# Gated linear recurrence, rotary cross-attention and quantized feed-forward layer

A Trainium2 kernel in raw Bass, and a series of changes to it. Each change is traced through the code, then its result is given.

The kernel takes 16 sequences of 256 tokens as `G` = 8 groups of `T` = 512 tokens, and every engine runs its own `Fori(0, G)` loop over the groups. Stage A computes the recurrence with its gate and down projection and makes keys, values and queries; stage B is the rotary cross attention; stage C is the three-layer feed-forward part. PE writes PSUM through `bankV` and three rings: `ringA` has one slot, `bankA`, while `ringB` and `ringC` have two slots each; `wait_free` holds PE until all earlier contents of a slot are released, and `wait_full` holds a reader until the slot is filled. ScalarE and VectorE empty the banks, Pool turns the per-token statistics into factors and does the rotation, and SP moves tiles and stacks the bf16 parts through the DRAM tensor `scr`. All order between engines comes from counting semaphores, awaited inside the loops at `g * per + k`.

## The inputs

The reference program's inputs, by name, type and shape:

~~~text
x: float32 [16, 256, 256]
ctx_1024: float32 [16, 256, 256]
mask_BxS2_if1: int32 [16, 256]
L0_attn_w_gate: float32 [512, 256]
L0_attn_w_down: float32 [256, 512]
L0_attn_w_a: float32 [256, 256]
L0_attn_w_i: float32 [256, 256]
L0_attn_w_v: float32 [256, 256]
L0_attn_decay_bias: float32 [256]
L0_attn_g_pre: float32 [256]
L0_attn_g_post: float32 [256]
L0_xattn_Wq: float32 [256, 256]
L0_xattn_bq: float32 [256]
L0_xattn_Wk: float32 [256, 256]
L0_xattn_bk: float32 [256]
L0_xattn_Wv: float32 [256, 256]
L0_xattn_bv: float32 [256]
L0_xattn_Wo: float32 [256, 256]
L0_xattn_bo: float32 [256]
L0_ffn_k0: bool [512, 1024]
L0_ffn_k1: bool [1024, 1024]
L0_ffn_k2: bool [1024, 256]
L0_ffn_s0: float32 []
L0_ffn_s1: float32 []
L0_ffn_s2: float32 []
~~~

## The kernel

This version passes the check below. Parts that the changes do not touch are left out, as marked.

~~~python
from contextlib import ExitStack
import numpy as np
import concourse.bass as bass
from concourse import mybir
F32 = mybir.dt.float32
BF16 = mybir.dt.bfloat16
F16 = mybir.dt.float16
U8 = mybir.dt.uint8
I32 = mybir.dt.int32
ALU = mybir.AluOpType
ACT = mybir.ActivationFunctionType
AX = mybir.AxisListType
RADD = bass.bass_isa.ReduceOp.add
P = 128
NB, S, D = 16, 256, 256
H, DH = 16, 16
F_GATE = 512
F_FFN = 1024
CHUNK = 64
T = 512
G = NB * S // T
NT = T // P
CT = D // P
SEQS = T // S
HG = 4
NHG = H // HG
VW = 32
PARTS_Q = (0, 0, 1, 0, 2, 1)
PARTS_K = (0, 1, 0, 2, 0, 1)
R_MASK = len(PARTS_Q) * DH
R_MAX = R_MASK + 1
K_SCORE = R_MASK + 1
K_SHIFTED = R_MASK + 3
ROUND = 12582912.0
NEG = -3.3895313892515355e38
U_SCALE = 1e10
W1_SCALE = 1.0 / 16.0
A_ITEMS = (
# ... lines 39 to 45 left out
    + [("down", p, 1) for p in range(2)]
    + [("x1T", c, 1) for c in range(CT)]
    + [("kv", t, 1) for t in range(NT)]
    + [("q", p, 1) for p in range(2)]
    + [("krT", c, 1) for c in range(CT)]
    + [("qrT", c, 1) for c in range(CT)]
)
B_ITEMS = (
    [("score", u, 1) for u in range(NT * NHG)]
    + [("maxT", 0, 1)]
    + [("shifted", u, 1) for u in range(2 * SEQS * NHG)]
    + [("oTok", t, 1) for t in range(NT)]
    + [("oT", 0, 1), ("wo", 0, 1), ("x2T", 0, 1)]
)
C_ITEMS = (
    [("l0", m, 1) for m in range(F_FFN // P)]
    + [("l1", m, 1) for m in range(F_FFN // P)]
    + [("l2", p, 1) for p in range(2)]
)
class Count:
    def __init__(self, sem, per):
        self.sem, self.per = sem, per
    def wait(self, eng, g, k, then=None):
        eng.wait_ge(self.sem, g * self.per + k)
        if then is not None:
            then()
class Ring:
    def __init__(self, items, slots, full, free):
        assert len(items) % slots == 0
        self.where, n_full, n_free = {}, [0] * slots, [0] * slots
        self.readers = {(name, k): readers for name, k, readers in items}
        for n, (name, k, readers) in enumerate(items):
            s = n % slots
            self.where[(name, k)] = (s, n_full[s], n_free[s])
            n_full[s] += 1
            n_free[s] += readers
        self.full = [Count(x, n) for x, n in zip(full, n_full)]
        self.free = [Count(x, n) for x, n in zip(free, n_free)]
    def slot(self, name, k=0):
        return self.where[(name, k)][0]
    def wait_free(self, pe, g, name, k=0, then=None):
        s, _, freed = self.where[(name, k)]
        self.free[s].wait(pe, g, freed, then)
    def wait_full(self, eng, g, name, k=0, then=None):
        s, filled, _ = self.where[(name, k)]
        self.full[s].wait(eng, g, filled + 1, then)
    def wait_released(self, eng, g, name, k=0, then=None):
        s, _, freed = self.where[(name, k)]
        self.free[s].wait(eng, g, freed + self.readers[(name, k)], then)
    def fill(self, ins, name, k=0):
        ins.then_inc(self.full[self.slot(name, k)].sem, 1)
    def release(self, ins, name, k=0):
        ins.then_inc(self.free[self.slot(name, k)].sem, 1)
def build(nc, A, out):
    with ExitStack() as ctx:
        def sb(name, shape, dt):
            return ctx.enter_context(nc.sbuf_tensor(name, shape, dt))
        def sem(name):
            return ctx.enter_context(nc.semaphore(name))
        def count(name, per):
            return Count(sem(name), per)
        bankA = ctx.enter_context(nc.psum_tensor("bankA", [P, 512], F32))
        bankV = ctx.enter_context(nc.psum_tensor("bankV", [P, 512], F32))
        slotB = [ctx.enter_context(nc.psum_tensor(f"slotB{i}", [P, 1024], F32)) for i in range(2)]
        slotC = [ctx.enter_context(nc.psum_tensor(f"slotC{i}", [P, 512], F32)) for i in range(2)]
        w_iva = sb("w_iva", [P, CT, 3 * D], BF16)
        w_gate = sb("w_gate", [P, CT, F_GATE], BF16)
        w_down = sb("w_down", [P, F_GATE // P, D], BF16)
        w_kv = sb("w_kv", [P, CT, 2 * D], F32)
        w_q = sb("w_q", [P, CT, D], F32)
# ... lines 116 to 146 left out
        xb = x1
        x1T = iv[:, :, :].rearrange("p n d -> p (n d)").rearrange("p (c t) -> p c t", t=T)
        cT = sb("cT", [P, CT, T], F32)
        kb, kt1, kt2 = (b[:, :, :].rearrange("p c t -> p (c t)").rearrange("p (n d) -> p n d", n=NT)
                        for b in (av, sq, rec))
        qb, qt1, qt2 = ya, iv, xg
        part01 = sg[:, 2:4, :].rearrange("p n f -> p (n f)").bitcast(BF16)\
            .rearrange("p (i c t) -> p i c t", i=2, t=T)
        part = [part01[:, 0], part01[:, 1], xqT]
        rest = sg[:, 0:2, :]
        v_aug = sb("v_aug", [P, NT, H, VW], F32)
        q_st = sb("q_st", [P, H, T], BF16)
        k_st = sb("k_st", [P, H, T], BF16)
        st = sb("st", [P, 24, NT], F32)
        bn = sb("bn", [P, NT, 6], F32)
        mv = sb("mv", [P, NT, 2], F32)
        rstd = sb("rstd", [P, NT], F32)
        idle = sb("idle", [P, 66], F32)
        junk = sb("junk", [P, D], BF16)
        nmax = sb("nmax", [P, P], F32)
        m_hi = sb("m_hi", [NT * H, P], BF16)
        m_lo = sb("m_lo", [NT * H, P], BF16)
        pr = [sb(f"pr{i}", [P, 2, HG, S], F32) for i in range(2)]
        oS = sb("oS", [P, NHG, T], F32)
        rden = sb("rden", [P, NT, H], F32)
        oN = sb("oN", [P, NT, D], F32)
        oT = oS[:, 0:CT, :]
        x2 = sb("x2", [P, NT, D], F32)
# ... lines 175 to 196 left out
        scr = nc.dram_tensor("scr", [2, 3, D, T], BF16).ap()
        mscr = nc.dram_tensor("mscr", [NB * S], BF16).ap()
        w_in = sem("w_in")
        prep = sem("prep")
        prep_sum = sem("prep_sum")
        consts = sem("consts")
        m_out = sem("m_out")
        ready = sem("ready")
        ringA = Ring(A_ITEMS, 1, [sem("a_full")], [sem("a_free")])
        ringB = Ring(B_ITEMS, 2, [sem("b_full0"), sem("b_full1")], [sem("b_free0"), sem("b_free1")])
        ringC = Ring(C_ITEMS, 2, [sem("c_full0"), sem("c_full1")], [sem("c_free0"), sem("c_free1")])
        x_in = count("x_in", 16)
        c_in = count("c_in", 16)
        ssq1 = count("ssq1", NT)
        mx1 = count("mx1", 1)
        sc1 = count("sc1", 1)
        q1 = count("q1", NT)
        ig_s = count("ig_s", NT)
        sq_s = count("sq_s", 1)
        rec_s = count("rec_s", CT * SEQS)
        ssq2 = count("ssq2", NT)
        mx2 = count("mx2", 1)
        sc2 = count("sc2", 1)
        q2 = count("q2", NT)
        mx3 = count("mx3", 1)
        sc3 = count("sc3", 1)
        q3 = count("q3", NT)
        mv_s = count("mv_s", 1)
        rstd_s = count("rstd_s", 1)
        x1_s = count("x1_s", NT)
        xb_s = count("xb_s", 1)
        kb_s = count("kb_s", NT)
        kr_s = count("kr_s", 1)
        qr_s = count("qr_s", 1)
        hi_s = count("hi_s", 2 * CT)
        ml_s = count("ml_s", 2)
        parts_out = count("parts_out", 2 * 3 * 16)
        st_in = count("st_in", (len(PARTS_Q) + len(PARTS_K) + 1) * 16)
        pv_done = count("pv_done", SEQS * NHG)
        pv_free = count("pv_free", SEQS * NHG)
        mhi_s = count("mhi_s", 1)
        max_in = count("max_in", 2 * NT * 16)
        mv2_s = count("mv2_s", 1)
        rstd2_s = count("rstd2_s", 1)
        x2_s = count("x2_s", NT)
        xh_s = count("xh_s", 1)
        h0h_s = count("h0h_s", F_FFN // P)
        h1h_s = count("h1h_s", F_FFN // P)
        mv3_s = count("mv3_s", 1)
        rstd3_s = count("rstd3_s", 1)
        y_s = count("y_s", NT)
        out_s = count("out_s", 16)
        dA = sem("dA")
        dB = sem("dB")
        dC = sem("dC")
        aA = sem("aA")
        pA = sem("pA")
        pB = sem("pB")
        pC = sem("pC")
        N_WIN = 16 * 15
        x_v = A["x"].rearrange("(n p) d -> p n d", p=P)
        cT_v = A["ctxT"].rearrange("(c p) t -> p c t", p=P)
        out_v = out.rearrange("(n p) d -> p n d", p=P)
        block = ctx.enter_context(nc.Block())
        @block.sync
        def _(sp):
            def load(dst, src):
                sp.dma_start(dst, src).then_inc(w_in, 16)
            for i, name in enumerate(("waT", "wiT", "wvT")):
                load(w5[:, SPLIT5[i]:SPLIT5[i + 1]].rearrange("p (k n) -> p k n", n=D),
                     A[name].rearrange("(k p) n -> p k n", p=P))
            load(w5[:, SPLIT5[3]:SPLIT5[4]].rearrange("p (k n) -> p k n", n=F_GATE),
                 A["wgT"].rearrange("(k p) n -> p k n", p=P))
            load(w5[:, SPLIT5[4]:SPLIT5[5]].rearrange("p (k n) -> p k n", n=D),
                 A["wdT"].rearrange("(k p) n -> p k n", p=P))
            load(mask_s, A["mask"])
            load(svec[:, :], A["svec"])
            load(k0_8, A["k0"].rearrange("(k p) n -> p k n", p=P))
            load(k1_8, A["k1"].rearrange("(k p) n -> p k n", p=P))
            load(k2_8, A["k2"].rearrange("(k p) n -> p k n", p=P))
            load(rows[:, :, :], A["rows"])
            load(rope[:, :, :, :], A["rope"])
            load(dbias[:, :], A["dbias"])
            load(w_kv[:, :, :], A["wkvT"].rearrange("(k p) n -> p k n", p=P))
            sp.dma_start(w_q[:, :, :], A["wqT"].rearrange("(k p) n -> p k n", p=P)).then_inc(w_in, 16)
            sp.dma_start(w_o[:, :, :], A["woT"].rearrange("(k p) n -> p k n", p=P)).then_inc(w_in, 16)
            def load_x(g):
                tile, token = sp.snap(g * NT), sp.snap(g * T)
                x_free, c_free = (sp.snap(g * c.per) for c in (x1_s, kb_s))
                sp.wait_ge(x1_s.sem, x_free)
                sp.dma_start(x[:, :, :], x_v[:, bass.ds(tile, NT), :]).then_inc(x_in.sem, 16)
                sp.wait_ge(kb_s.sem, c_free)
                sp.dma_start(cT[:, :, :], cT_v[:, :, bass.ds(token, T)]).then_inc(c_in.sem, 16)
            def stack(g, n):
                if n == 0:
                    pv_done.wait(sp, g, 0)
                ml_s.wait(sp, g, n + 1)
                for i in range(3):
                    sp.dma_start(scr[n, i].rearrange("(c p) t -> p c t", p=P), part[i][:, :, :])\
                        .then_inc(parts_out.sem, 16)
                if n == 0:
                    sp.dma_start(k_st[R_MASK:R_MASK + 1, :, :],
                                 mscr[bass.ds(g * T, T)].rearrange("(o t) -> o t", o=1)
                                 .unsqueeze(1).broadcast_to([1, H, T])).then_inc(st_in.sem, 16)
                parts_out.wait(sp, g, 3 * 16 * (n + 1))
                dst, which = ((k_st, PARTS_K), (q_st, PARTS_Q))[n]
                for s, i in enumerate(which):
                    sp.dma_start(dst[DH * s:DH * (s + 1), :, :],
                                 scr[n, i].rearrange("(h d) t -> d h t", d=DH)).then_inc(st_in.sem, 16)
            def store(g):
                tile, full = sp.snap(g * NT), sp.snap(g * y_s.per + NT)
                sp.wait_ge(y_s.sem, full)
                sp.dma_start(out_v[:, bass.ds(tile, NT), :], y[:, :, :]).then_inc(out_s.sem, 16)
            sp.wait_ge(ready, 1)
            sp.dma_start(mscr.rearrange("(b s) -> b s", s=S), mneg).then_inc(m_out, 16)
            sp.wait_ge(m_out, 16)
            with sp.Fori(0, G) as g:
                load_x(g)
                stack(g, 0)
                stack(g, 1)
                store(g)
            sp.wait_ge(out_s.sem, G * 16)
        @block.gpsimd
        def _(pool):
            pool.memset(ident[:, :], 0.0).then_inc(consts, 1)
            pool.memset(cst[:, 0:1], -ROUND)
            pool.memset(cst[:, 1:2], 1.0)
            pool.memset(half4[:, :], -0.5)
            pool.memset(one4[:, :], -1.0)
            pool.memset(restart[:, :, :], 0.0)
            pool.memset(nmax[:, :], 0.0)
            pool.memset(idle[:, :], 0.0)
            pool.memset(v_aug[:, :, :, :], 1.0)
            pool.wait_ge(consts, 1)
            pool.affine_select(out=ident[:, :], in_=ident[:, :], compare_op=ALU.not_equal, fill=1.0,
                               base=0, pattern=[[-1, P]], channel_multiplier=1).then_inc(consts, 1)
            pool.wait_ge(prep, 5)
            pool.partition_all_reduce(wstat[:, 1, :], wstat[:, 0, :], P, RADD).then_inc(prep_sum, 1)
            pool.wait_ge(prep, 17)
            pool.partition_all_reduce(wstat[:, 4, :], wstat[:, 3, :], P, RADD).then_inc(prep_sum, 1)
            pool.wait_ge(w_in, 16 * 16)
            def spare():
                spares[0] = spares[0] % 64 + 1
                pool.tensor_tensor(idle[:, spares[0]:spares[0] + 1], idle[:, 0:1], idle[:, 0:1], ALU.add)
            spares = [0]
            N_PA, N_PB, N_PC = 19, 2, 2
            k = {"A": 0, "B": 0, "C": 0}
            def link(g, stage, ins):
                s, n = {"A": (pA, N_PA), "B": (pB, N_PB), "C": (pC, N_PC)}[stage]
                ins.then_inc(s, 1)
                k[stage] += 1
                pool.wait_ge(s, g * n + k[stage])
                spare()
            def inv_root(g, stage, dst, src, scale, eps):
                link(g, stage, pool.tensor_scalar(dst, src, scale, eps, ALU.mult, ALU.add))
                link(g, stage, pool.tensor_tensor(dst, dst, half4[:, :], ALU.pow))
            def factors(g, ssq, mx, base, scales):
                n, xs, rc, c = (st[:, base + i, :] for i in range(4))
                if ssq is None:
                    link(g, "A", pool.tensor_scalar(xs, mx, 1e-5, None, ALU.max))
                else:
                    inv_root(g, "A", n, ssq, 1.0 / D, 1e-6)
                    link(g, "A", pool.tensor_tensor(xs, n, mx, ALU.mult))
                    link(g, "A", pool.tensor_scalar(xs, xs, 1e-5, None, ALU.max))
                for i, j in enumerate(scales):
                    pool.tensor_scalar(st[:, base + 4 + i, :], xs, wsk[:, j:j + 1], None, ALU.mult)
                link(g, "A", pool.tensor_tensor(rc, xs, one4[:, :], ALU.pow))
                if ssq is not None:
                    link(g, "A", pool.tensor_tensor(rc, rc, n, ALU.mult))
                return pool.tensor_scalar(c, rc, 127.0, None, ALU.mult)
            def a_stats1(g):
                ssq1.wait(pool, g, NT, then=spare)
                mx1.wait(pool, g, 1, then=spare)
                factors(g, st[:, 0, :], st[:, 1, :], 2, (0, 1, 2)).then_inc(sc1.sem, 1)
            def a_stats2(g):
                ssq2.wait(pool, g, NT, then=spare)
                mx2.wait(pool, g, 1, then=spare)
                factors(g, st[:, 9, :], st[:, 10, :], 11, (3,)).then_inc(sc2.sem, 1)
            def a_stats3(g):
                mx3.wait(pool, g, 1, then=spare)
                factors(g, None, st[:, 16, :], 17, (4,)).then_inc(sc3.sem, 1)
            def a_norm(g):
                mv_s.wait(pool, g, 1, then=spare)
                link(g, "A", pool.tensor_scalar(rstd[:, :], mv[:, :, 1], 1.0, 1e-5, ALU.mult, ALU.add))
                pool.tensor_tensor(rstd[:, :], rstd[:, :], half4[:, :], ALU.pow).then_inc(rstd_s.sem, 1)
            def a_bias(g):
                ringA.wait_full(pool, g, "x1T", CT - 1, then=spare)
                pool.tensor_tensor(xb[:, :, :], x1[:, :, :],
                                   bo.unsqueeze(1).broadcast_to([P, NT, D]), ALU.add).then_inc(xb_s.sem, 1)
            def rotate(g, b, t1, t2):
                for n in range(NT):
                    cos = rope[:, 0, n % 2, :].unsqueeze(1).broadcast_to([P, H, DH])
                    bh = b[:, n, :].rearrange("p (h d) -> p h d", d=DH)
                    pool.tensor_tensor(t1[:, n, :].rearrange("p (h d) -> p h d", d=DH), bh, cos, ALU.mult)
                    for e in range(2):
                        sin = rope[:, 1, n % 2, e::2].unsqueeze(1).broadcast_to([P, H, DH // 2])
                        o = t2[:, n, :].rearrange("p (h d) -> p h d", d=DH)
                        ins = pool.tensor_tensor(o[:, :, e::2], bh[:, :, 1 - e::2], sin, ALU.mult)
                link(g, "A", ins)
                return pool.tensor_tensor(t1[:, :, :], t1[:, :, :], t2[:, :, :], ALU.add)
            def a_rotate_k(g):
                kb_s.wait(pool, g, NT, then=spare)
                rotate(g, kb, kt1, kt2).then_inc(kr_s.sem, 1)
            def a_rotate_q(g):
                ringA.wait_released(pool, g, "q", 1, then=spare)
                rotate(g, qb, qt1, qt2).then_inc(qr_s.sem, 1)
            def a_parts(g, n):
                ringA.wait_released(pool, g, ("krT", "qrT")[n], CT - 1, then=spare)
                if n:
                    parts_out.wait(pool, g, 3 * 16, then=spare)
                link(g, "A", pool.tensor_copy(part[1][:, :, :], rest[:, :, :]))
                pool.tensor_tensor(part[2][:, :, :], rest[:, :, :], part[1][:, :, :], ALU.subtract)\
                    .then_inc(ml_s.sem, 1)
            def b_norm(g):
                mv2_s.wait(pool, g, 1, then=spare)
                link(g, "B", pool.tensor_scalar(rstd2[:, :], mv2[:, :, 1], 1.0, 1e-5, ALU.mult, ALU.add))
                link(g, "B", pool.tensor_tensor(rstd2[:, :], rstd2[:, :], half4[:, :], ALU.pow))
                pool.tensor_copy(rstd2[:, :], rstd2[:, :]).then_inc(rstd2_s.sem, 1)
            def c_norm(g):
                mv3_s.wait(pool, g, 1, then=spare)
                link(g, "C", pool.tensor_scalar(rstd3[:, :], mv3[:, :, 1], 1.0, 1e-5, ALU.mult, ALU.add))
                link(g, "C", pool.tensor_tensor(rstd3[:, :], rstd3[:, :], half4[:, :], ALU.pow))
                pool.tensor_copy(rstd3[:, :], rstd3[:, :]).then_inc(rstd3_s.sem, 1)
            with pool.Fori(0, G) as g:
                k.update(A=0, B=0, C=0)
                a_stats1(g)
                a_stats2(g)
                a_stats3(g)
                a_norm(g)
# ... lines 426 to 431 left out
                c_norm(g)
                assert (k["A"], k["B"], k["C"]) == (N_PA, N_PB, N_PC), k
        @block.scalar
        def _(act):
            N_AA = 1
# ... lines 437 to 439 left out
            def link(g, ins):
                ins.then_inc(aA, 1)
                k["A"] += 1
                act.wait_ge(aA, g * N_AA + k["A"])
            def a_squares1(g):
                x_in.wait(act, g, 16)
                for n in range(NT):
                    ssq1.wait(act, g, n)
                    act.activation(junk[:, :], x[:, n, :], ACT.Square, accum_out=st[:, 0, n:n + 1])\
                       .then_inc(ssq1.sem, 1)
            def a_unround(g, name, c, dst):
                ringA.wait_full(act, g, name, c)
                ringA.release(act.activation(dst, bankA[:, :], ACT.Identity, bias=neg_round), name, c)
# ... lines 453 to 464 left out
            def a_decay(g):
                for c in range(CT):
                    ringA.wait_full(act, g, "aT", c)
                    ins = act.activation(av[:, c, :], bankA[:, :], ACT.Sigmoid, bias=dbias[:, c:c + 1])
                    ringA.release(ins, "aT", c)
                ringA.wait_released(act, g, "aT", CT - 1)
                link(g, act.activation(sq[:, :, :], av[:, :, :], ACT.Square))
                act.activation(sq[:, :, :], sq[:, :, :], ACT.Sqrt, scale=-1.0, bias=one1).then_inc(sq_s.sem, 1)
            def a_squares2(g):
                for p in range(2):
                    ringA.wait_full(act, g, "rec", p)
                    for e in range(2):
                        n = 2 * p + e
                        ssq2.wait(act, g, n)
                        ins = act.activation(junk[:, :], bankA[:, D * e:D * e + D], ACT.Square,
                                             accum_out=st[:, 9, n:n + 1])
                        ins.then_inc(ssq2.sem, 1)
            def a_silu(g):
                sc2.wait(act, g, 1)
                for n in range(NT):
                    ringA.wait_full(act, g, "gate", n)
                    ins = act.activation(sg[:, n, :], bankA[:, :], ACT.Silu, scale=st[:, 15, n:n + 1])
                    ringA.release(ins, "gate", n)
            def a_x1T(g):
                for c in range(CT):
                    ringA.wait_full(act, g, "x1T", c)
                    ringA.release(act.activation(x1T[:, c, :], bankA[:, :], ACT.Copy), "x1T", c)
            def a_first_part(g, n):
                parts_out.wait(act, g, 3 * 16 * n)
                for c in range(CT):
                    ringA.wait_full(act, g, ("krT", "qrT")[n], c)
                    act.activation(part[0][:, c, :], bankA[:, :], ACT.Copy).then_inc(hi_s.sem, 1)
            def b_max_rows(g):
                max_in.wait(act, g, 0)
                ringB.wait_full(act, g, "maxT")
                act.activation(m_hi[:, :], slotB[ringB.slot("maxT")][0:NT * H, 0:P], ACT.Copy)\
                   .then_inc(mhi_s.sem, 1)
                mhi_s.wait(act, g, 1)
                ringB.wait_released(act, g, "maxT")
                for r, m in ((R_MAX, m_hi), (R_MAX + 1, m_lo)):
                    for n in range(NT):
                        act.dma_start(q_st[r:r + 1, :, n * P:(n + 1) * P], m[n * H:(n + 1) * H, :])\
                           .then_inc(max_in.sem, 16)
            def b_exp(g):
                for i in range(SEQS * NHG):
                    pv_done.wait(act, g, max(i - 1, 0))
                    for c in range(2):
                        ringB.wait_full(act, g, "shifted", 2 * i + c)
# ... lines 513 to 519 left out
            def b_values(g, i):
                pv_done.wait(act, g, i + 1)
                b, hg = divmod(i, NHG)
                act.activation(oS[:, hg, b * S:(b + 1) * S], bankV[:, 0:S], ACT.Copy).then_inc(pv_free.sem, 1)
            def b_oT(g):
                ringB.wait_full(act, g, "oT")
                ringB.release(act.activation(oT[:, :, :].rearrange("p c t -> p (c t)"),
                                             slotB[ringB.slot("oT")][:, :], ACT.Copy), "oT")
            def b_xh(g):
                ringB.wait_full(act, g, "x2T")
                act.activation(xh[:, :, :].rearrange("p c t -> p (c t)"),
                               slotB[ringB.slot("x2T")][:, :], ACT.Copy).then_inc(xh_s.sem, 1)
            def c_first_part(g, name, m, dst, done):
                ringC.wait_full(act, g, name, m)
                act.activation(dst[:, m, :], slotC[ringC.slot(name, m)][:, :], ACT.Relu).then_inc(done.sem, 1)
            with act.Fori(0, G) as g:
                k.update(A=0)
# ... lines 537 to 560 left out
        def _(pe):
# ... lines 562 to 564 left out
            def a_transpose(g, name, c, src):
                ringA.wait_free(pe, g, name, c)
                for n in range(NT):
                    ins = pe.transpose(bankA[:, n * P:(n + 1) * P], src[:, n, c * P:(c + 1) * P], ident[:, :])
                ringA.fill(ins, name, c)
            def a_project(g, name, k, out_cols, w, cols, xT, tiles):
                ringA.wait_free(pe, g, name, k)
                kt = xT.shape[1]
                for i, n in enumerate(tiles):
                    for c in range(kt):
                        ins = pe.matmul(bankA[:, i * out_cols:(i + 1) * out_cols],
                                        xT[:, c, n * P:(n + 1) * P], w[:, c, cols[0]:cols[1]],
                                        start=c == 0, stop=c == kt - 1)
                ringA.fill(ins, name, k)
# ... lines 579 to 592 left out
            def a_recurrence(g):
                rec_s.wait(pe, g, CT * SEQS)
                for p in range(2):
                    ringA.wait_free(pe, g, "rec", p)
                    for e in range(2):
                        for c in range(CT):
                            n = 2 * p + e
                            ins = pe.transpose(bankA[:, e * D + c * P:e * D + (c + 1) * P],
                                               rec[:, c, n * P:(n + 1) * P], ident[:, :])
                    ringA.fill(ins, "rec", p)
# ... lines 603 to 615 left out
            def a_qkv(g):
                x1_s.wait(pe, g, NT)
                for c in range(CT):
                    a_transpose(g, "x1T", c, x1)
                c_in.wait(pe, g, 16)
                for n in range(NT):
                    a_project(g, "kv", n, 2 * D, w_kv, (0, 2 * D), cT, [n])
                ringA.wait_released(pe, g, "x1T", CT - 1)
                for p in range(2):
                    a_project(g, "q", p, D, w_q, (0, D), x1T, [2 * p, 2 * p + 1])
# ... lines 626 to 631 left out
            def b_scores(g):
                st_in.wait(pe, g, st_in.per)
                for n in range(NT):
                    b = n // 2
# ... lines 636 to 644 left out
            def b_max_transpose(g):
                for un in (NT * NHG - 2, NT * NHG - 1):
                    ringB.wait_released(pe, g, "score", un)
                ringB.wait_free(pe, g, "maxT")
                ins = pe.transpose(slotB[ringB.slot("maxT")][:, 0:P], nmax[:, :], ident[:, :])
                ringB.fill(ins, "maxT")
# ... lines 651 to 661 left out
            def b_weighted(g, i):
                b, hg = divmod(i, NHG)
                pv_free.wait(pe, g, i)
                for c in range(2):
                    ringB.wait_released(pe, g, "shifted", 2 * i + c)
                    for j in range(HG):
                        ins = pe.matmul(bankV[j * VW:(j + 1) * VW, 0:S], v_aug[:, 2 * b + c, hg * HG + j, :],
                                        pr[i % 2][:, c, j, :], start=c == 0, stop=c == 1,
                                        tile_position=(0, j * VW))
                ins.then_inc(pv_done.sem, 1)
            def b_attend(g):
                max_in.wait(pe, g, max_in.per)
                for i in range(SEQS * NHG):
                    b_shifted(g, i)
                    if i >= 1:
                        b_weighted(g, i - 1)
                b_weighted(g, SEQS * NHG - 1)
            def b_project(g):
                pv_free.wait(pe, g, SEQS * NHG)
                for n in range(NT):
                    ringB.wait_free(pe, g, "oTok", n)
# ... lines 683 to 711 left out
            def c_layer(g, name, m, w, parts, kt):
                ringC.wait_free(pe, g, name, m)
                dst = slotC[ringC.slot(name, m)]
                for i, (a, c) in enumerate((a, c) for c in range(kt) for a in parts):
                    ins = pe.matmul(dst[:, :], w[:, c, m * P:(m + 1) * P], a[:, c, :],
                                    start=i == 0, stop=i == 2 * kt - 1)
                ringC.fill(ins, name, m)
            def c_last_layer(g, p):
                ringC.wait_free(pe, g, "l2", p)
                dst = slotC[ringC.slot("l2", p)]
                for e in range(2):
                    n = 2 * p + e
                    for i, (a, c) in enumerate((a, c) for c in range(F_FFN // P) for a in (h1h, h1l)):
                        ins = pe.matmul(dst[:, e * D:(e + 1) * D], a[:, c, n * P:(n + 1) * P], w_2[:, c, :],
                                        start=i == 0, stop=i == 2 * F_FFN // P - 1)
                ringC.fill(ins, "l2", p)
            def c_all(g):
# ... lines 729 to 731 left out
                for m in (F_FFN // P - 2, F_FFN // P - 1):
                    ringC.wait_released(pe, g, "l0", m)
                for m in range(F_FFN // P):
                    c_layer(g, "l1", m, w_1, (h0h, h0l), F_FFN // P)
                for m in (F_FFN // P - 2, F_FFN // P - 1):
                    ringC.wait_released(pe, g, "l1", m)
                for p in range(2):
                    c_last_layer(g, p)
# ... lines 740 to 750 left out
        def _(dve):
            steps = [0]
            def prepared(ins):
                steps[0] += 1
                ins.then_inc(prep, 1)
            def settle(ins=None):
                if ins is not None:
                    prepared(ins)
                dve.wait_ge(prep, steps[0])
# ... lines 760 to 813 left out
            N = {"A": 11, "B": 8, "C": 4}
            chain = {"A": dA, "B": dB, "C": dC}
            k = {"A": 0, "B": 0, "C": 0}
            def mark(stage, ins):
                ins.then_inc(chain[stage], 1)
                k[stage] += 1
            def link(g, stage, ins=None):
                if ins is not None:
                    mark(stage, ins)
                dve.wait_ge(chain[stage], g * N[stage] + k[stage])
            def bank2(b):
                return b[:, :].rearrange("p (n d) -> p n d", d=D)
            def over_tokens(row, n):
                return row.unsqueeze(1).broadcast_to([P, n, D])
            def a_scale(g):
                x_in.wait(dve, g, 16)
                link(g, "A", dve.tensor_tensor(xg[:, :, :], x[:, :, :], over_tokens(g_pre, NT), ALU.mult))
                dve.tensor_reduce(st[:, 1, :], xg[:, :, :], AX.X, ALU.max, apply_absolute_value=True)\
                   .then_inc(mx1.sem, 1)
            def a_round(g, src, factor, ready_, done):
                ready_.wait(dve, g, 1)
                for n in range(NT):
                    dve.tensor_scalar(src[:, n, :], src[:, n, :], st[:, factor, n:n + 1], ROUND,
                                      ALU.mult, ALU.add).then_inc(done.sem, 1)
            def a_gated_value(g):
                for n in range(NT):
                    ig_s.wait(dve, g, n + 1)
                    ins = dve.scalar_tensor_tensor(iv[:, n, :], bankA[:, D:2 * D], st[:, 8, n:n + 1],
                                                   iv[:, n, :], ALU.mult, ALU.mult)
                    ringA.release(ins, "iv", n)
            def a_scans(g):
# ... lines 845 to 857 left out
                link(g, "A", dve.scalar_tensor_tensor(u, u, 1.0, sq[:, :, :], ALU.min, ALU.mult))
                for c in range(CT):
                    for b in range(SEQS):
                        t = slice(b * S, (b + 1) * S)
                        dve.tensor_tensor_scan(rec[:, c, t], av[:, c, t], u[:, c, t], 0.0, ALU.mult, ALU.add)\
                           .then_inc(rec_s.sem, 1)
            def a_residual(g):
                for p in range(2):
                    n = slice(2 * p, 2 * p + 2)
                    ssq2.wait(dve, g, 2 * p + 2)
                    mark("A", dve.tensor_tensor(xg[:, n, :], bank2(bankA), over_tokens(g_post, 2), ALU.mult))
                    ins = dve.scalar_tensor_tensor(x2r[:, n, :], x[:, n, :], 2.0, bank2(bankA),
                                                   ALU.mult, ALU.add)
                    ringA.release(ins, "rec", p)
                link(g, "A")
                ringA.wait_released(dve, g, "rec", 1)
                dve.tensor_reduce(st[:, 10, :], xg[:, :, :], AX.X, ALU.max, apply_absolute_value=True)\
                   .then_inc(mx2.sem, 1)
            def a_gate_max(g):
                for n in range(NT):
                    ringA.wait_released(dve, g, "gate", n)
                    ins = dve.tensor_reduce(st[:, 16, n:n + 1], sg[:, n, :], AX.X, ALU.max,
                                            apply_absolute_value=True)
                ins.then_inc(mx3.sem, 1)
            def normalize(g, stage, src, bn_, mv_, done, rstd_, ready_, dst, out_sem):
                for n in range(NT):
# ... lines 884 to 894 left out
            def a_down(g):
                for p in range(2):
                    ringA.wait_full(dve, g, "down", p)
                    for e in range(2):
                        n = 2 * p + e
                        ins = dve.scalar_tensor_tensor(x2r[:, n, :], bankA[:, e * D:(e + 1) * D],
                                                       st[:, 21, n:n + 1], x2r[:, n, :], ALU.mult, ALU.add)
                    ringA.release(ins, "down", p)
                ringA.wait_released(dve, g, "down", 1)
                normalize(g, "A", x2r, bn, mv, mv_s, rstd, rstd_s, x1, x1_s)
            def a_kv(g):
                for n in range(NT):
                    ringA.wait_full(dve, g, "kv", n)
                    dve.tensor_tensor(kb[:, n, :], bankA[:, 0:D], bk, ALU.add).then_inc(kb_s.sem, 1)
                    ins = dve.tensor_tensor(v_aug[:, n, :, 0:DH],
                                            bankA[:, D:2 * D].rearrange("p (h d) -> p h d", d=DH),
                                            bv.rearrange("p (h d) -> p h d", d=DH), ALU.add)
                    ringA.release(ins, "kv", n)
            def a_q(g):
                for p in range(2):
                    ringA.wait_full(dve, g, "q", p)
                    ins = dve.tensor_tensor(qb[:, 2 * p:2 * p + 2, :], bank2(bankA), over_tokens(bq, 2), ALU.add)
                    ringA.release(ins, "q", p)
            def a_rest(g, i):
                ml_s.wait(dve, g, i)
                for c in range(CT):
                    hi_s.wait(dve, g, CT * i + c + 1)
                    ins = dve.tensor_tensor(rest[:, c, :], bankA[:, :], part[0][:, c, :], ALU.subtract)
                    ringA.release(ins, ("krT", "qrT")[i], c)
            def b_max(g):
                for n in range(NT):
                    for hg in range(NHG):
                        un = n * NHG + hg
                        ringB.wait_full(dve, g, "score", un)
                        ins = dve.tensor_reduce(
                            nmax[:, n * H + hg * HG:n * H + (hg + 1) * HG],
                            slotB[ringB.slot("score", un)][:, :].rearrange("p (h s) -> p h s", s=S),
                            AX.X, ALU.max, negate=True)
                        ringB.release(ins, "score", un)
            def b_max_low(g):
                mhi_s.wait(dve, g, 1)
                ins = dve.tensor_tensor(m_lo[:, :], slotB[ringB.slot("maxT")][0:NT * H, 0:P], m_hi[:, :],
                                        ALU.subtract)
                ringB.release(ins, "maxT")
            def b_divide(g):
                for n in range(NT):
                    ringB.wait_full(dve, g, "oTok", n)
                    o = slotB[ringB.slot("oTok", n)][:, 0:H * VW].rearrange("p (h w) -> p h w", w=VW)
                    link(g, "B", dve.reciprocal(rden[:, n, :], o[:, :, DH]))
                    ins = dve.tensor_tensor(oN[:, n, :].rearrange("p (h d) -> p h d", d=DH), o[:, :, 0:DH],
                                            rden[:, n, :].unsqueeze(2).broadcast_to([P, H, DH]), ALU.mult)
                    ringB.release(ins, "oTok", n)
# ... lines 947 to 960 left out
            def c_second_part(g, name, m, hi, lo, done):
                done.wait(dve, g, m + 1)
                ins = dve.scalar_tensor_tensor(lo[:, m, :], slotC[ringC.slot(name, m)][:, :], 0.0,
                                               hi[:, m, :], ALU.max, ALU.subtract)
                ringC.release(ins, name, m)
            def c_out(g):
                out_s.wait(dve, g, 0)
                for p in range(2):
                    ringC.wait_full(dve, g, "l2", p)
                    ins = dve.scalar_tensor_tensor(y[:, 2 * p:2 * p + 2, :], bank2(slotC[ringC.slot("l2", p)]),
                                                   fsc[:, 5:6], x2[:, 2 * p:2 * p + 2, :], ALU.mult, ALU.add)
                    ringC.release(ins, "l2", p)
                for p in range(2):
                    ringC.wait_released(dve, g, "l2", p)
                normalize(g, "C", y, bn3, mv3, mv3_s, rstd3, rstd3_s, y, y_s)
            with dve.Fori(0, G) as g:
# ... lines 977 to 1000 left out
def _rope_table():
    inv = (1.0 / 10000.0 ** (np.arange(0, DH, 2, dtype=np.float32) / DH)).astype(np.float32)
    f = np.arange(S, dtype=np.float32)[:, None] * inv[None, :]
    emb = np.concatenate([f, f], axis=-1)
    sign = np.where(np.arange(DH) % 2 == 0, -1.0, 1.0).astype(np.float32)
    t = np.stack([np.cos(emb), np.sin(emb) * sign]).astype(np.float32)
    return np.ascontiguousarray(t.reshape(2, 2, P, DH).transpose(2, 0, 1, 3))
def kernel(**inputs):
    import concourse.bacc as bacc
    from concourse.bass_utils import run_bass_kernel_spmd
    a = {n: np.asarray(v) for n, v in inputs.items()}
    def bcast(v):
        return np.broadcast_to(v, (P,) + v.shape)
    arrays = {
        "x": a["x"].reshape(NB * S, D),
        "ctxT": a["ctx_1024"].reshape(NB * S, D).T,
        "mask": a["mask_BxS2_if1"],
        "waT": a["L0_attn_w_a"].T, "wiT": a["L0_attn_w_i"].T, "wvT": a["L0_attn_w_v"].T,
        "wgT": a["L0_attn_w_gate"].T, "wdT": a["L0_attn_w_down"].T,
        "dbias": a["L0_attn_decay_bias"].reshape(CT, P).T,
        "wqT": a["L0_xattn_Wq"].T, "woT": a["L0_xattn_Wo"].T,
        "wkvT": np.concatenate([a["L0_xattn_Wk"].T, a["L0_xattn_Wv"].T], axis=1),
        "rows": bcast(np.stack([a["L0_attn_g_pre"], a["L0_attn_g_post"], a["L0_xattn_bk"],
                                a["L0_xattn_bq"], a["L0_xattn_bv"], a["L0_xattn_bo"]])),
        "svec": bcast(np.stack([a["L0_ffn_s0"], a["L0_ffn_s1"], a["L0_ffn_s2"]])),
        "k0": a["L0_ffn_k0"], "k1": a["L0_ffn_k1"],
        "k2": a["L0_ffn_k2"],
        "rope": _rope_table(),
    }
    arrays = {n: np.ascontiguousarray(v) for n, v in arrays.items()}
    nc = bacc.Bacc("TRN2", target_bir_lowering=False, num_devices=1)
    aps = {n: nc.dram_tensor("in_" + n, v.shape, mybir.dt.from_np(v.dtype), kind="ExternalInput").ap()
           for n, v in arrays.items()}
    out = nc.dram_tensor("out", (NB * S, D), F32, kind="ExternalOutput").ap()
    build(nc, aps, out)
    r = run_bass_kernel_spmd(nc, [{"in_" + n: v for n, v in arrays.items()}], core_ids=[0])
    return r.results[0]["out"].reshape(NB, S, D)
~~~

## The check

Each version is built for the chip and then run in the instruction-level simulator with its race detector on. The run must end, and the outputs must be finite and agree with the reference within bounds. A version can fail by a data race (a PSUM bank conflict among them), a semaphore race, a deadlock, NaN or inf, wrong values, a read of memory that it has not written, or a refusal by the build. The simulator fills memory that was never written with NaN and refuses most reads of bytes that still belong to an earlier tile.

## Change 1, to the kernel above

~~~diff
--- before.py
+++ after.py
@@ -63,10 +63,11 @@
     + [("l2", p, 1) for p in range(2)]
 )
 class Count:
-    def __init__(self, sem, per):
-        self.sem, self.per = sem, per
+    def __init__(self, sem, per, primed=False):
+        self.sem, self.per, self.base = sem, per, int(primed)
     def wait(self, eng, g, k, then=None):
-        eng.wait_ge(self.sem, g * self.per + k)
+        assert self.base + k > 0
+        eng.wait_ge(self.sem, g * self.per + (self.base + k))
         if then is not None:
             then()
 class Ring:
@@ -80,7 +81,7 @@
             n_full[s] += 1
             n_free[s] += readers
         self.full = [Count(x, n) for x, n in zip(full, n_full)]
-        self.free = [Count(x, n) for x, n in zip(free, n_free)]
+        self.free = [Count(x, n, primed=True) for x, n in zip(free, n_free)]
     def slot(self, name, k=0):
         return self.where[(name, k)][0]
     def wait_free(self, pe, g, name, k=0, then=None):
@@ -102,8 +103,8 @@
             return ctx.enter_context(nc.sbuf_tensor(name, shape, dt))
         def sem(name):
             return ctx.enter_context(nc.semaphore(name))
-        def count(name, per):
-            return Count(sem(name), per)
+        def count(name, per, primed=False):
+            return Count(sem(name), per, primed)
         bankA = ctx.enter_context(nc.psum_tensor("bankA", [P, 512], F32))
         bankV = ctx.enter_context(nc.psum_tensor("bankV", [P, 512], F32))
         slotB = [ctx.enter_context(nc.psum_tensor(f"slotB{i}", [P, 1024], F32)) for i in range(2)]
@@ -162,6 +163,7 @@
         mv = sb("mv", [P, NT, 2], F32)
         rstd = sb("rstd", [P, NT], F32)
         idle = sb("idle", [P, 66], F32)
+        prime = sb("prime", [1, 16], F32)
         junk = sb("junk", [P, D], BF16)
         nmax = sb("nmax", [P, P], F32)
         m_hi = sb("m_hi", [NT * H, P], BF16)
@@ -207,14 +209,14 @@
         ringC = Ring(C_ITEMS, 2, [sem("c_full0"), sem("c_full1")], [sem("c_free0"), sem("c_free1")])
         x_in = count("x_in", 16)
         c_in = count("c_in", 16)
-        ssq1 = count("ssq1", NT)
+        ssq1 = count("ssq1", NT, primed=True)
         mx1 = count("mx1", 1)
         sc1 = count("sc1", 1)
         q1 = count("q1", NT)
         ig_s = count("ig_s", NT)
         sq_s = count("sq_s", 1)
         rec_s = count("rec_s", CT * SEQS)
-        ssq2 = count("ssq2", NT)
+        ssq2 = count("ssq2", NT, primed=True)
         mx2 = count("mx2", 1)
         sc2 = count("sc2", 1)
         q2 = count("q2", NT)
@@ -223,19 +225,19 @@
         q3 = count("q3", NT)
         mv_s = count("mv_s", 1)
         rstd_s = count("rstd_s", 1)
-        x1_s = count("x1_s", NT)
+        x1_s = count("x1_s", NT, primed=True)
         xb_s = count("xb_s", 1)
-        kb_s = count("kb_s", NT)
+        kb_s = count("kb_s", NT, primed=True)
         kr_s = count("kr_s", 1)
         qr_s = count("qr_s", 1)
         hi_s = count("hi_s", 2 * CT)
-        ml_s = count("ml_s", 2)
-        parts_out = count("parts_out", 2 * 3 * 16)
+        ml_s = count("ml_s", 2, primed=True)
+        parts_out = count("parts_out", 2 * 3 * 16, primed=True)
         st_in = count("st_in", (len(PARTS_Q) + len(PARTS_K) + 1) * 16)
-        pv_done = count("pv_done", SEQS * NHG)
-        pv_free = count("pv_free", SEQS * NHG)
+        pv_done = count("pv_done", SEQS * NHG, primed=True)
+        pv_free = count("pv_free", SEQS * NHG, primed=True)
         mhi_s = count("mhi_s", 1)
-        max_in = count("max_in", 2 * NT * 16)
+        max_in = count("max_in", 2 * NT * 16, primed=True)
         mv2_s = count("mv2_s", 1)
         rstd2_s = count("rstd2_s", 1)
         x2_s = count("x2_s", NT)
@@ -245,7 +247,7 @@
         mv3_s = count("mv3_s", 1)
         rstd3_s = count("rstd3_s", 1)
         y_s = count("y_s", NT)
-        out_s = count("out_s", 16)
+        out_s = count("out_s", 16, primed=True)
         dA = sem("dA")
         dB = sem("dB")
         dC = sem("dC")
@@ -253,7 +255,8 @@
         pA = sem("pA")
         pB = sem("pB")
         pC = sem("pC")
-        N_WIN = 16 * 15
+        primed = ringA.free + ringB.free + ringC.free + [
+            ssq1, ssq2, ml_s, parts_out, pv_done, pv_free, max_in, out_s, x1_s, kb_s]
         x_v = A["x"].rearrange("(n p) d -> p n d", p=P)
         cT_v = A["ctxT"].rearrange("(c p) t -> p c t", p=P)
         out_v = out.rearrange("(n p) d -> p n d", p=P)
@@ -315,7 +318,7 @@
                 stack(g, 0)
                 stack(g, 1)
                 store(g)
-            sp.wait_ge(out_s.sem, G * 16)
+            sp.wait_ge(out_s.sem, G * 16 + 1)
         @block.gpsimd
         def _(pool):
             pool.memset(ident[:, :], 0.0).then_inc(consts, 1)
@@ -327,6 +330,8 @@
             pool.memset(nmax[:, :], 0.0)
             pool.memset(idle[:, :], 0.0)
             pool.memset(v_aug[:, :, :, :], 1.0)
+            for i, c in enumerate(primed):
+                pool.memset(prime[:, i:i + 1], 0.0).then_inc(c.sem, 1)
             pool.wait_ge(consts, 1)
             pool.affine_select(out=ident[:, :], in_=ident[:, :], compare_op=ALU.not_equal, fill=1.0,
                                base=0, pattern=[[-1, P]], channel_multiplier=1).then_inc(consts, 1)
~~~

The change starts the ring free semaphores and ten counts at one through Pool memsets of `prime`, and adds that one inside `Count.wait` and in the final `out_s` wait. Two things are to be checked: whether `load_x`'s own thresholds on `x1_s` and `kb_s` keep `x` and `cT` until their last reads, and whether every `Count.wait` satisfies the new assertion and stands for the same event.

`load_x` asks for 4g on `x1_s` and `kb_s`. Both now begin at one, so the third of the previous group's four increments meets it, which alone would not cover the kv matmuls of tile 3. SP, though, reaches `load_x(g)` behind `stack` with n = 1 of group g - 1, whose `ml_s` wait needs both `a_parts` of that group. The second follows the release of `("qrT", 1)`. `A_ITEMS` has one slot and puts `x1T`, four `kv` and two `q` before `qrT`, so `kv` 3 was filled and read, and PE had passed `x1_s.wait(pe, g, NT)`. `x` and `cT` are free.

The printed waits with k = 0 are the first `wait_free` of each slot and those on `ssq1`, `ssq2`, `parts_out`, `pv_done`, `pv_free`, `max_in`, `ml_s` and `out_s`. All are primed, so `self.base + k` is 1. Start and threshold rise together, so `g * per + k` real increments are still needed. The 5 + 10 = 15 memsets fit 16 columns and precede Pool's first wait.

Verdict: it passes the check.

Result: the version passed the check.

## Change 2, on top of change 1

~~~diff
--- before.py
+++ after.py
@@ -285,7 +285,7 @@
             sp.dma_start(w_o[:, :, :], A["woT"].rearrange("(k p) n -> p k n", p=P)).then_inc(w_in, 16)
             def load_x(g):
                 tile, token = sp.snap(g * NT), sp.snap(g * T)
-                x_free, c_free = (sp.snap(g * c.per) for c in (x1_s, kb_s))
+                x_free, c_free = (sp.snap(g * c.per + 1) for c in (x1_s, kb_s))
                 sp.wait_ge(x1_s.sem, x_free)
                 sp.dma_start(x[:, :, :], x_v[:, bass.ds(tile, NT), :]).then_inc(x_in.sem, 16)
                 sp.wait_ge(kb_s.sem, c_free)
~~~

The change adds one to the two thresholds that `load_x` snaps for `x1_s` and `kb_s`, both of which start at one. Two things are to be checked: whether each threshold is met only after the previous group's last reads of `x` and `cT`, and whether `load_x` at `g = 0` is let through by the memsets of `prime` without a circular wait.

`x1_s` receives one from a memset of `prime` and `NT` = 4 per group, so 4g + 1 is the memset plus all increments of groups 0 to g - 1. They come from the `normalize` call in `a_down` that turns `x2r` into `x1`. `x` is read by `a_squares1` and `a_scale`, whose `ssq1` and `mx1` Pool awaits before `a_norm` makes `rstd`, and by `a_residual`, which waits for the release of `("rec", 1)`. Four finished tiles of `x1` lie behind all of these. `kb_s` counts the adds in `a_kv`; the fourth stands behind `wait_full` of `kv` 3, raised by PE's last matmul on `cT`. Both thresholds come after the last reads.

At g = 0 both thresholds are 1. `primed` has 15 entries, and `x1_s` and `kb_s` are the last two. Their memsets stand before `pool.wait_ge(consts, 1)`, Pool's first wait, so they need nothing from SP. Pool's later `w_in` wait for 256 is met by SP's 16 loads, all issued before the loop. No circle forms.

Verdict: it passes the check.

Result: the version passed the check.

## Change 3, to the kernel above

~~~diff
--- before.py
+++ after.py
@@ -369,7 +369,7 @@
                 mx1.wait(pool, g, 1, then=spare)
                 factors(g, st[:, 0, :], st[:, 1, :], 2, (0, 1, 2)).then_inc(sc1.sem, 1)
             def a_stats2(g):
-                ssq2.wait(pool, g, NT, then=spare)
+                ringA.wait_released(pool, g, "rec", 1, then=spare)
                 mx2.wait(pool, g, 1, then=spare)
                 factors(g, st[:, 9, :], st[:, 10, :], 11, (3,)).then_inc(sc2.sem, 1)
             def a_stats3(g):
~~~

The change makes `a_stats2` on Pool wait for the release of `("rec", 1)` in `ringA` where it waited for `NT` counts of `ssq2`. Two things are to be checked: whether that release is given only after all four `a_squares2` writes to `st[:, 9, :]` have completed, and whether the awaited `a_free` count can be reached only by that release and those before it.

`a_squares2` on ACT makes four writes to `st[:, 9, n:n + 1]`, each with one increment of `ssq2`, and no other printed line raises that semaphore. In `a_residual`, DVE at p = 1 passes `ssq2.wait(dve, g, 2 * p + 2)`, that is 4g + 4, before it issues the `scalar_tensor_tensor` that carries `ringA.release(ins, "rec", p)`. All four writes are complete before that release. `a_residual` waits for nothing that `a_stats2` produces, so Pool's new wait closes no circle.

`ringA` has one slot, so every release of the ring raises `a_free`. `wait_released` asks for `freed + self.readers[(name, k)]`, the sum over all items up to `("rec", 1)`. The next item has that same sum as its `freed`, and PE waits for it in `wait_free` before filling. Readers of a later item release only after its fill, as `a_silu` does behind `wait_full`, so no later release can make up the count. `mx2`, awaited next, is raised by DVE after its own `wait_released` for the same item. Pool reads finished values.

Verdict: it passes the check.

Result: the version passed the check.

## Change 4, to the kernel above

~~~diff
--- before.py
+++ after.py
@@ -864,7 +864,7 @@
             def a_residual(g):
                 for p in range(2):
                     n = slice(2 * p, 2 * p + 2)
-                    ssq2.wait(dve, g, 2 * p + 2)
+                    ringA.wait_full(dve, g, "rec", p)
                     mark("A", dve.tensor_tensor(xg[:, n, :], bank2(bankA), over_tokens(g_post, 2), ALU.mult))
                     ins = dve.scalar_tensor_tensor(x2r[:, n, :], x[:, n, :], 2.0, bank2(bankA),
                                                    ALU.mult, ALU.add)
@@ -1023,8 +1023,8 @@
         "rows": bcast(np.stack([a["L0_attn_g_pre"], a["L0_attn_g_post"], a["L0_xattn_bk"],
                                 a["L0_xattn_bq"], a["L0_xattn_bv"], a["L0_xattn_bo"]])),
         "svec": bcast(np.stack([a["L0_ffn_s0"], a["L0_ffn_s1"], a["L0_ffn_s2"]])),
-        "k0": a["L0_ffn_k0"], "k1": a["L0_ffn_k1"],
-        "k2": a["L0_ffn_k2"],
+        "k0": a["L0_ffn_k0"].view(np.uint8), "k1": a["L0_ffn_k1"].view(np.uint8),
+        "k2": a["L0_ffn_k2"].view(np.uint8),
         "rope": _rope_table(),
     }
     arrays = {n: np.ascontiguousarray(v) for n, v in arrays.items()}
~~~

The change makes `a_residual` wait for the fill of `("rec", p)` instead of for `ssq2`, and passes `k0`, `k1` and `k2` as uint8 views. Two things are to be checked: whether `a_squares2` has finished reading `bankA` before the release in `a_residual` lets PE refill it, and whether ScalarE and VectorE are kept from accessing `bankA` at the same time.

PE raises the fill of `("rec", p)` with its last transpose. `a_squares2` on ACT waits for that fill and reads `bankA` twice. `a_residual` on DVE now waits for the same fill, reads `bankA` twice, and its second read carries the only printed release of the item. No wait in it concerns ACT, so at p = 0 the release can let PE write `("rec", 1)` over columns that ACT has still to read. That is one fault.

`bankA` is `[P, 512]` F32, so 2,048 bytes per partition, one bank, and both engines read all 128 partitions. After the fill of `("rec", 0)`, ACT's Square for n = 0 has only `ssq2.wait(act, g, n)` besides, which orders ACT with itself. DVE's product into `xg` and its `scalar_tensor_tensor` into `x2r` have only the fill. Nothing orders them with the Square. The Trainium skill's page "PSUM — Partial Sum Buffer" counts two reads of one bank and quadrant by different engines as a collision that returns wrong data. This is met before the refill, which needs the second DVE read finished.

Verdict: it fails with a data race.

Result: the version failed with a data race.

~~~text
PsumBankConflict: PSUM bank conflict (core 0): Activation READ(bankA) and the earlier DVE READ(bankA) both use PSUM bank 0, partitions 0-31, and nothing orders them: the earlier instruction is DVE instruction #75 and engine Activation is only synchronized with DVE instructions through #73. Two engines may not access one 2048-byte PSUM bank within the same 32-partition quadrant at the same time, reads included and whether or not their bytes overlap (here partitions 0-127 on DVE and 0-127 on Activation): the bank is one single-ported RAM per partition and the hardware does not arbitrate. On trn2 the NEFF runs to completion and NRT reports TRAINIUM_NC_ERROR_TYPE_PSUM_COLLISION (NRT_EXEC_COMPLETED_WITH_ERR, code 1004), a colliding read can return corrupted data and a colliding Activation or DVE write is mostly dropped; measured for every pairing of a PE write, an Activation read or write and a DVE read or write in one block, clean across quadrants and across banks. Order the two with a semaphore wait, or put them on different banks. (neuron-cc's scheduler fences such pairs, in a pass concourse does not run; Tile serializes the accesses to each PSUM bank.)
[cut]
~~~

## Change 5, on top of change 3

~~~diff
--- before.py
+++ after.py
@@ -336,9 +336,7 @@
             pool.partition_all_reduce(wstat[:, 4, :], wstat[:, 3, :], P, RADD).then_inc(prep_sum, 1)
             pool.wait_ge(w_in, 16 * 16)
             def spare():
-                spares[0] = spares[0] % 64 + 1
-                pool.tensor_tensor(idle[:, spares[0]:spares[0] + 1], idle[:, 0:1], idle[:, 0:1], ALU.add)
-            spares = [0]
+                pool.tensor_tensor(idle[:, 0:1], idle[:, 1:2], idle[:, 2:3], ALU.add)
             N_PA, N_PB, N_PC = 19, 2, 2
             k = {"A": 0, "B": 0, "C": 0}
             def link(g, stage, ins):
@@ -1023,8 +1021,8 @@
         "rows": bcast(np.stack([a["L0_attn_g_pre"], a["L0_attn_g_post"], a["L0_xattn_bk"],
                                 a["L0_xattn_bq"], a["L0_xattn_bv"], a["L0_xattn_bo"]])),
         "svec": bcast(np.stack([a["L0_ffn_s0"], a["L0_ffn_s1"], a["L0_ffn_s2"]])),
-        "k0": a["L0_ffn_k0"], "k1": a["L0_ffn_k1"],
-        "k2": a["L0_ffn_k2"],
+        "k0": a["L0_ffn_k0"].view(np.uint8), "k1": a["L0_ffn_k1"].view(np.uint8),
+        "k2": a["L0_ffn_k2"].view(np.uint8),
         "rope": _rope_table(),
     }
     arrays = {n: np.ascontiguousarray(v) for n, v in arrays.items()}
~~~

The change makes every `spare` add `idle[:, 1:2]` and `idle[:, 2:3]` into `idle[:, 0:1]` instead of rotating through 64 columns, and passes `k0` to `k2` as uint8 views. Two things are to be checked: whether successive writes of `idle[:, 0:1]` need no ordering beyond Pool's program order, and whether the memset of `idle` is ordered before the first read of columns 1 and 2.

In `a_stats1`, `ssq1.wait(pool, g, NT, then=spare)` issues one `spare` and `mx1.wait(pool, g, 1, then=spare)` issues the next. Both now write `idle[:, 0:1]`. Neither carries a `then_inc`, and the wait between them is on `mx1`, raised by DVE's `tensor_reduce`, which says nothing about the first `spare`. The Trainium skill's page "GPSIMD Engine Reference" states that completion gates only what waits on an instruction's semaphore and does not hold back the next Pool instruction. Two writes of one column therefore stand with no order between them, at the first two spares of the loop.

Columns 1 and 2 are now only read after the memset of `idle`. In the version it starts from, the first `spare` read column 0 and overwrote column 1 of the same memset, behind the same waits on `consts`, `prep` and `w_in`, so this place is unchanged.

On a chip each core serves its own partitions in turn, both writes store the same zero, and no printed line reads column 0. Only the race detector's rule is broken.

Verdict: it fails with a data race.

Result: the version failed with a data race.

~~~text
RaceCondition: Single-core race (core 0)
WRITE(idle) without proper synchronization with prior op WRITE(idle) which is Pool instruction #20, but this WRITE is only synchronized with Pool instructions through #18.
Prior Instruction I-167 :  PL TensorTensor wait:S[ssq1]>=R[Pool_tmp_164] out=[dt.float32@idle_set:[[66, 128], [1, 1]]] in=[dt.float32@idle_set+1:[[66, 128], [1, 1]], dt.float32@idle_set+2:[[66, 128], [1, 1]]] op=AluOpType.add 
Current Instruction I-171 :  PL TensorTensor wait:S[mx1]>=R[Pool_tmp_168] out=[dt.float32@idle_set:[[66, 128], [1, 1]]] in=[dt.float32@idle_set+1:[[66, 128], [1, 1]], dt.float32@idle_set+2:[[66, 128], [1, 1]]] op=AluOpType.add 
~~~
